# A change to a kernel

A Trainium2 kernel in Tile for eight cores. Each change is traced through the code before it is run; then its result is given, and at the end why.

## The reference

~~~python
import numpy as np
import jax
import jax.numpy as jnp
def _softmax(x, axis=-1):
    return jax.nn.softmax(x, axis=axis)
def _gelu(x):
    return jax.nn.gelu(x, approximate=True)
def _silu(x):
    return jax.nn.silu(x)
def _sigmoid(x):
    return jax.nn.sigmoid(x)
def _layernorm(x, axis=-1, eps=1e-05):
    m = jnp.mean(x, axis=axis, keepdims=True)
    v = jnp.var(x, axis=axis, keepdims=True)
    return (x - m) / jnp.sqrt(v + eps)
def _scatter_add(tgt, idx, src, axis=0):
    return tgt.at[idx].add(src)
def _segment_sum(src, seg, n):
    return jax.ops.segment_sum(src, seg, n)
kernel_name = 'mk_adj_preln_d1_adj_r2_e95156'
def setup_float32(seed: int=0):
    np.random.seed(seed)
    _w = jnp.asarray
    def _rec_inputs():
        import jax
        import jax.numpy as jnp
        _gk = jax.random.key(0)
        x = -0.0005207 + 1.001 * jax.random.normal(jax.random.fold_in(_gk, 1), (4096, 128), jnp.float32)
        _w = (1.0 + jnp.arange(4096, dtype=jnp.float32)) ** (-0.5)
        _w = _w / _w.mean()
        _pij = jnp.clip(0.000488281 * _w[:, None] * _w[None, :], 0.0, 1.0)
        _a = jax.random.uniform(jax.random.fold_in(_gk, 2), (4096, 4096)) < _pij
        _a = jnp.logical_or(_a, jnp.eye(4096, dtype=bool))
        _af = _a.astype(jnp.float32)
        _af = _af * jax.random.uniform(jax.random.fold_in(_gk, 3), (4096, 4096), jnp.float32, 0.05, 1)
        adj = _af
        return (x, adj)
    x, adj = _rec_inputs()
    def _L0_gnn_setup():
        import jax, jax.numpy as jnp
        import numpy as np
        N = 4096
        D = 128
        L = 3
        def _cxin_conv(x, a, eps, W, b):
            ax = a @ x
            h = ax + (1.0 + eps[0]) * ax
            for i in range(L):
                h = jax.nn.relu(h @ W[i].T + b[i])
            return h
        key = jax.random.key(0)
        ks = jax.random.split(key, 8)
        s = 1.0 / np.sqrt(D)
        return {'x1': jax.random.normal(ks[0], (N, D), jnp.float32), 'x2': jax.random.normal(ks[1], (N, D), jnp.float32), 'G1': jax.random.uniform(ks[2], (N, N), jnp.float32), 'G2': jax.random.uniform(ks[3], (N, N), jnp.float32), 'eps1': jnp.zeros((1,), jnp.float32), 'eps2': jnp.zeros((1,), jnp.float32), 'W1': jax.random.normal(ks[4], (L, D, D), jnp.float32) * s, 'b1': jnp.zeros((L, D), jnp.float32), 'W2': jax.random.normal(ks[5], (L, D, D), jnp.float32) * s, 'b2': jnp.zeros((L, D), jnp.float32), 'Wm': jax.random.normal(ks[6], (D, 2 * D), jnp.float32) * (1.0 / np.sqrt(2 * D)), 'bm': jnp.zeros((D,), jnp.float32)}
    _L0_gnn_all = _L0_gnn_setup()
    _L0_gnn_in = {k: v for k, v in _L0_gnn_all.items() if k in ('x2', 'eps1', 'eps2', 'W1', 'b1', 'W2', 'b2', 'Wm', 'bm')}
    del _L0_gnn_all
    return {'x': x, 'adj': adj, 'L0_gnn_x2': _L0_gnn_in['x2'], 'L0_gnn_eps1': _L0_gnn_in['eps1'], 'L0_gnn_eps2': _L0_gnn_in['eps2'], 'L0_gnn_W1': _L0_gnn_in['W1'], 'L0_gnn_b1': _L0_gnn_in['b1'], 'L0_gnn_W2': _L0_gnn_in['W2'], 'L0_gnn_b2': _L0_gnn_in['b2'], 'L0_gnn_Wm': _L0_gnn_in['Wm'], 'L0_gnn_bm': _L0_gnn_in['bm']}
def reference_float32(x, adj, L0_gnn_x2, L0_gnn_eps1, L0_gnn_eps2, L0_gnn_W1, L0_gnn_b1, L0_gnn_W2, L0_gnn_b2, L0_gnn_Wm, L0_gnn_bm):
    import jax
    import jax.numpy as jnp
    def _L0_gnn_ref(x1, x2, G1, G2, eps1, eps2, W1, b1, W2, b2, Wm, bm):
        import jax, jax.numpy as jnp
        import numpy as np
        N = 4096
        D = 128
        L = 3
        def _cxin_conv(x, a, eps, W, b):
            ax = a @ x
            h = ax + (1.0 + eps[0]) * ax
            for i in range(L):
                h = jax.nn.relu(h @ W[i].T + b[i])
            return h
        out1 = _cxin_conv(x1, G1, eps1, W1, b1)
        out2 = _cxin_conv(x2, G2, eps2, W2, b2)
        merged = jnp.concatenate((out1, out2), axis=1)
        return merged @ Wm.T + bm
    h = jnp.maximum(_layernorm(x, axis=-1), 0.0)
    x = x + _L0_gnn_ref(h, L0_gnn_x2, adj, adj, L0_gnn_eps1, L0_gnn_eps2, L0_gnn_W1, L0_gnn_b1, L0_gnn_W2, L0_gnn_b2, L0_gnn_Wm, L0_gnn_bm)
    return x
_drawn_inputs = setup_float32
def setup_float32(seed=0):
    import zlib
    import numpy as np
    out = dict(_drawn_inputs(seed))
    spreads = {'L0_gnn_b1': (0.0, 0.1), 'L0_gnn_b2': (0.0, 0.1), 'L0_gnn_bm': (0.0, 0.1)}
    factors = {}
    for name, (base, spread) in spreads.items():
        noise = np.random.default_rng([zlib.crc32(name.encode()), seed]).standard_normal(out[name].shape)
        drawn = base * np.exp(spread * noise) if base else spread * noise
        out[name] = jnp.asarray(drawn.astype(out[name].dtype))
    for name, factor in factors.items():
        out[name] = (out[name] * factor).astype(out[name].dtype)
    return out
def setup_inputs():
    return {k: jnp.asarray(v).astype(jnp.bfloat16) for k, v in setup_float32(0).items()}
def reference(**inputs):
    out = reference_float32(**{k: v.astype(jnp.float32) for k, v in inputs.items()})
    return jax.tree.map(lambda v: v.astype(jnp.bfloat16), out)
~~~

## The kernel

This version passes the check below.

~~~python
from contextlib import ExitStack
import concourse.bass as bass
from concourse import mybir
from concourse.libnrt import get_dma_mask_from_physical
from concourse.replica_groups import logical_to_physical_core_id
from concourse.masks import make_identity
BF = mybir.dt.bfloat16
F32 = mybir.dt.float32
ALU = mybir.AluOpType
ACTF = mybir.ActivationFunctionType
ENG = mybir.EngineType
KT = 16
R = 512
H = 2048
WARM = 14
CHUNKS = [(0, 2, 128), (256, 2, 128)]
def place(g):
    return 2 * (g % 2) + g // 2
def input_shard_spec():
    return {
        "adj": (None, "hbm"),
        "x": ("hbm", None),
        "L0_gnn_x2": ("hbm", None),
    }
def kernel(tc, ins, outs):
    nc = tc.nc
    x, adj, x2 = ins["x"], ins["adj"], ins["L0_gnn_x2"]
    W = [ins["L0_gnn_W1"], ins["L0_gnn_W2"]]
    B = [ins["L0_gnn_b1"], ins["L0_gnn_b2"]]
    EPS = [ins["L0_gnn_eps1"], ins["L0_gnn_eps2"]]
    Wm, bm = ins["L0_gnn_Wm"], ins["L0_gnn_bm"]
    out = outs[0]
    n_ = [t_ * p_ for _, t_, p_ in CHUNKS]
    with ExitStack() as es:
        sb = es.enter_context(tc.tile_pool(name="sb", bufs=1))
        ps = es.enter_context(tc.tile_pool(name="ps", bufs=1, space=bass.MemoryType.PSUM))
        es.enter_context(tc.manual_schedule())
        def st(shape, dt, name):
            return sb.tile(shape, dt, name=name, tag=name)
        def pt(shape, dt, name, tag, bufs):
            return ps.tile(shape, dt, name=name, tag=tag, bufs=bufs)
        xg = [st([128, 4, 128], BF, f"xg{g}") for g in range(4)]
        x2t = [st([128, 1, 1024], BF, f"x2t{h}") for h in range(2)]
        def rows(t, k0, n):
            return t[k0 * 128:(k0 + n) * 128, :].rearrange("(k p) d -> p k d", p=128)
        wr = [st([128, 3 - b, 128], BF, f"wr{b}") for b in range(2)]
        wmr = st([128, 256], BF, "wmr")
        sm = st([6, 128], BF, "sm")
        bmz = st([128, 128], BF, "bmz")
        epsz = [st([128, 1], BF, f"epsz{b}") for b in range(2)]
        xres = [st([p_, t_, 128], BF, f"xres{ch}") for ch, (_, t_, p_) in enumerate(CHUNKS)]
        for t in epsz:
            nc.vector.memset(t[:], 0.0)
        nc.vector.memset(bmz[:], 0.0)
        nc.sync.dma_start(out=xg[0][:], in_=rows(x, 0, 4))
        w0r = st([128, 128], BF, "w0r")
        nc.gpsimd.dma_start(out=w0r[:], in_=W[1][0])
        nc.scalar.preload_act_table(ACTF.Sqrt)
        ident = st([128, 128], BF, "ident")
        make_identity(nc, ident[:])
        def epsload(b):
            nc.gpsimd.dma_start(out=epsz[b][0:1, :], in_=EPS[b][:].rearrange("(o d) -> o d", o=1))
        epsload(1)
        def xload(g, i):
            nc.gpsimd.dma_start(out=xg[g][:, 2 * i:2 * i + 2], in_=rows(x, 4 * g + 2 * i, 2))
        def wload(b):
            nc.gpsimd.dma_start(out=wr[b][:], in_=W[b][b:3, :, :].rearrange("l o i -> (l o) i").rearrange(
                "(p r) i -> p r i", r=3 - b))
        xload(1, 0)
        def smload(b):
            nc.gpsimd.dma_start(out=sm[3 * b:3 * b + 3, :], in_=B[b][:, :])
        smload(0)
        wload(1)
        smload(1)
        epsload(0)
        order = [("t", 0), (0, 0, 2), (0, 2, 2), (1, 0, 4), (0, 4, 4), ("t", 1), (1, 4, 4),
                 (0, 8, 4), (0, 12, 4), (1, 8, 4), (1, 12, 4)]
        at = {pc_: st([128, pc_[2], R], BF, f"at{pc_[0]}_{pc_[1]}") for pc_ in order if len(pc_) == 3}
        for arm in tc.SwitchCoreId([ENG.SP], n=256):
            rank = arm.logical % 8
            g, p = rank // 2, rank % 2
            for pc_ in order:
                if pc_[0] == "t":
                    nc.sync.dma_start_transpose(out=x2t[pc_[1]][:], in_=x2[pc_[1] * 1024:(pc_[1] + 1) * 1024, :])
                else:
                    s, k0, nk = pc_
                    off = H * (p if s else 1 - p) + R * place(g)
                    nc.sync.dma_start_transpose(out=at[pc_][:], in_=adj[off:off + R, k0 * 128:(k0 + nk) * 128])
            for ch, (r0, t_, p_) in enumerate(CHUNKS):
                mine = R * place(g) + r0
                nc.sync.dma_start(out=xres[ch][:], in_=x[mine:mine + t_ * p_, :].rearrange("(p t) d -> p t d", t=t_))
            for c0, c1 in ((0, 32), (32, 64), (64, 128)):
                nc.sync.dma_start(out=bmz[0:1, c0:c1], in_=bm[c0:c1].rearrange("(o d) -> o d", o=1))
        pace = st([1, 16], BF, "pace")
        def after(i, t):
            nc.gpsimd.tensor_copy(out=pace[0:1, i:i + 1], in_=t[0:1, 0, 0:1])
        after(0, at[0, 0, 2])
        xload(1, 1)
        nc.gpsimd.remote_dma_hostgen_rebase()
        after(1, at[0, 2, 2])
        xload(2, 0)
        after(2, at[1, 0, 4])
        xload(2, 1)
        after(3, at[0, 4, 4])
        xload(3, 0)
        def late_loads():
            after(4, hg[1][:, 3:4])
            xload(3, 1)
            after(5, hg[2][:, 3:4])
            wload(0)
        def last_load():
            after(8, x2t[1])
            after(9, at[1, 4, 4])
            after(6, mv_[3][:, 3:4])
            nc.gpsimd.dma_start(out=wmr[:], in_=Wm[:, :])
        def atk(s, k):
            for (s_, k0, nk), t in at.items():
                if s_ == s and k0 <= k < k0 + nk:
                    return t[:, k - k0, :]
        junk = st([128, 512], BF, "junk")
        nc.vector.memset(junk[:], 0.0)
        ones = st([128, 128], BF, "ones")
        nc.vector.memset(ones[:], 0.0)
        nc.vector.memset(ones[0:1, :], 1.0)
        lneps = st([128, 1], F32, "lneps")
        nc.vector.memset(lneps[:], 1e-5)
        wp = pt([128, 256], F32, "warm", "acc12561", 1)
        def ramp(n):
            for _ in range(n):
                nc.tensor.matmul(wp[:], lhsT=junk[:, 0:128], rhs=junk[:, 0:256], start=True, stop=True)
        ramp(WARM)
        hg = [st([128, 4, 128], BF, f"hg{g}") for g in range(4)]
        rs_, mv_ = {}, {}
        def stats(g):
            xv = xg[g]
            stt = st([128, 4, 6], F32, f"stt{g}")
            mv = st([128, 4, 2], F32, f"mv{g}")
            rs = st([128, 4], F32, f"rs{g}")
            for k in range(4):
                nc.vector.bn_stats(out=stt[:, k, :], in_=xv[:, k, :])
            for k in range(4):
                nc.vector.bn_aggr(out=mv[:, k, :], in_=stt[:, k, :])
            nc.scalar.activation(out=rs[:], in_=mv[:, :, 1], func=ACTF.Sqrt, bias=lneps[:])
            rs_[g], mv_[g] = rs, mv
        def norm(g):
            xv, rs, mv = xg[g], rs_[g], mv_[g]
            nc.vector.reciprocal(rs[:], rs[:])
            nb = st([128, 4], F32, f"nb{g}")
            nc.vector.scalar_tensor_tensor(out=nb[:], in0=mv[:, :, 0], scalar=-1.0, in1=rs[:], op0=ALU.mult, op1=ALU.mult)
            for k in range(2):
                nc.vector.tensor_scalar(hg[g][:, k, :], xv[:, k, :], rs[:, k:k + 1], nb[:, k:k + 1],
                                        op0=ALU.mult, op1=ALU.add)
            nc.vector.tensor_scalar(hg[g][:, 0:2, :], hg[g][:, 0:2, :], 0.0, None, op0=ALU.max)
            for k in range(2, 4):
                nc.scalar.activation(out=hg[g][:, k, :], in_=xv[:, k, :], func=ACTF.Relu,
                                     bias=nb[:, k:k + 1], scale=rs[:, k:k + 1])
        x2s = [st([128, 4, 128], BF, f"x2s{g}") for g in range(4)]
        esc = st([128, 2], F32, "esc")
        w0t = st([128, 128], BF, "w0t")
        def scale(b):
            pe = pt([128, 1], F32, f"peps{b}", "acc12560", 1)
            nc.tensor.matmul(pe[:], lhsT=ones[:], rhs=epsz[b][:], start=True, stop=True)
            nc.scalar.activation(out=esc[:, b:b + 1], in_=pe[:], func=ACTF.Copy, bias=2.0)
        def start():
            p = pt([128, 128], BF, "pw0", "mlp", 2)
            nc.tensor.transpose(p[:], w0r[:], ident[:])
            nc.scalar.activation(out=w0t[:], in_=p[:], func=ACTF.Copy)
            scale(1)
        def flip(g):
            p = pt([128, 4, 128], F32, f"px{g}", "mlp", 2)
            for k in range(4):
                j = (4 * (g % 2) + k) * 128
                nc.tensor.matmul(p[:, k, :], lhsT=x2t[g // 2][:, 0, j:j + 128], rhs=w0t[:], start=True, stop=True)
            nc.scalar.activation(out=x2s[g][:], in_=p[:], func=ACTF.Copy, scale=esc[:, 1:2])
        stat = [[hg[k // 4][:, k % 4, :] for k in range(KT)], [x2s[k // 4][:, k % 4, :] for k in range(KT)]]
        acc = {}
        def main(s, b, ks, chunks=None):
            chunks = [(0, R)] if s == 0 else [(r0, n_[i]) for i, (r0, _, _) in enumerate(CHUNKS) if chunks in (None, i)]
            for r0, n in chunks:
                if (s, r0, b) not in acc:
                    acc[s, r0, b] = pt([128, n], F32, f"acc{s}{r0}{b}", f"acc{s}{r0}{b}", 1)
            for k in ks:
                for r0, n in chunks:
                    nc.tensor.matmul(acc[s, r0, b][:], lhsT=stat[b][k], rhs=atk(s, k)[:, r0:r0 + n],
                                     start=(k == 0), stop=(k == KT - 1 and (s, b) != (1, 1)))
        wt = st([128, 2, 3, 128], BF, "wt")
        wmt = st([128, 2, 128], BF, "wmt")
        bias = st([128, 6], F32, "bias")
        def last_weights():
            p = pt([128, 2, 128], BF, "pwm", "acc001", 1)
            for h in range(2):
                nc.tensor.transpose(p[:, h, :], wmr[:, h * 128:(h + 1) * 128], ident[:])
            nc.scalar.activation(out=wmt[:], in_=p[:], func=ACTF.Copy)
        def weights(b):
            p = pt([128, 6, 128], BF, f"pw{b}", "mlp", 2)
            n = 3 - b
            for r in range(n):
                nc.tensor.transpose(p[:, r, :], wr[b][:, r, :], ident[:])
            if b:
                nc.tensor.transpose(p[:, 5, 0:6], sm[:, :], ident[0:6, 0:6])
            nc.vector.tensor_copy(out=wt[:, b, b:3].rearrange("q l o -> q (l o)").rearrange("q (p r) -> q r p", r=n), in_=p[:, 0:n, :])
            if b:
                nc.vector.tensor_copy(out=bias[:], in_=p[:, 5, 0:6])
            else:
                nc.vector.tensor_scalar(wt[:, b, 0, :], wt[:, b, 0, :], esc[:, b:b + 1], None, op0=ALU.mult)
        part = [st([128, 2, 256], BF, f"part{h}") for h in range(2)]
        own = [st([128, n], BF, f"own{ch}") for ch, n in enumerate(n_)]
        def send_out(b):
            for h in range(2):
                dst, src = part[h][:, b, :], acc[0, 0, b][:, h * 256:(h + 1) * 256]
                if b == 0:
                    nc.scalar.activation(out=dst, in_=src, func=ACTF.Copy)
                else:
                    nc.vector.tensor_copy(out=dst, in_=src)
        start()
        ramp(2)
        stats(0)
        flip(0)
        ramp(3)
        norm(0)
        main(0, 1, range(0, 2))
        main(0, 0, range(0, 2))
        flip(1)
        main(0, 1, range(2, 4))
        main(0, 0, range(2, 4))
        scale(0)
        weights(1)
        stats(1)
        norm(1)
        main(1, 1, range(0, 4))
        main(1, 0, range(0, 4))
        main(0, 1, range(4, 8))
        flip(2)
        flip(3)
        main(0, 0, range(4, 8))
        stats(2)
        norm(2)
        late_loads()
        main(1, 1, range(4, 8))
        main(1, 0, range(4, 8))
        main(0, 0, range(8, 12))
        main(0, 1, range(8, 12))
        stats(3)
        last_load()
        norm(3)
        main(0, 1, range(12, 16))
        send_out(1)
        main(0, 0, range(12, 16))
        send_out(0)
        weights(0)
        main(1, 1, range(8, 12))
        main(1, 0, range(8, 12))
        recv = [st([128, 2, 256], BF, f"recv{h}") for h in range(2)]
        gat = [st([p_, 8, t_, 128], BF, f"gat{ch}") for ch, (_, t_, p_) in enumerate(CHUNKS)]
        with tc.collective(replica_groups=[list(range(8))],
                           shared_outs=[*(t[:] for t in recv), *(t[:, 1:8] for t in gat)], sems=6) as cc:
            for arm in tc.SwitchCoreId([ENG.Pool], n=256):
                base, rank, node = arm.logical - arm.logical % 8, arm.logical % 8, arm.node_id_4
                p0 = logical_to_physical_core_id(base + (rank ^ 1), node)
                for ch in range(2):
                    cc.remote_dma(recv[ch][:], part[ch][:], remote_sem=cc.sems[ch], pid=p0 % 8,
                                  routing_id=arm.pa.rid,
                                  dma_engine_mask=get_dma_mask_from_physical(int(arm) % 128, p0))
            for ch in range(2):
                cc.wait_inc(cc.sems[ch], 16, acquire=[recv[ch][:]])
            def evac(b, t, src, bi):
                if b == 0:
                    nc.scalar.activation(out=t, in_=src, func=ACTF.Relu, bias=bi)
                else:
                    nc.vector.tensor_scalar(t, src, bi, 0.0, op0=ALU.add, op1=ALU.max)
            cur = {}
            def own_out(ch):
                a = acc[1, CHUNKS[ch][0], 0]
                if ch == 0:
                    nc.scalar.activation(out=own[ch][:], in_=a[:], func=ACTF.Copy)
                else:
                    nc.vector.tensor_tensor(out=own[ch][:], in0=a[:], in1=recv[ch][:, 0, :], op=ALU.add)
            def tile(ch, l, b):
                return pt([128, n_[ch]], F32, f"pm{ch}{l}{b}", f"acc00{b}" if ch else "mlp", 1 if ch else 2)
            def recv_in(ch):
                nc.tensor.matmul(acc[1, CHUNKS[ch][0], 1][:], lhsT=ident[:], rhs=recv[ch][:, 1, :], start=False, stop=True)
            def h_out(ch, l, b, pm):
                t = st([128, n_[ch]], BF, f"h{ch}{l}{b}")
                evac(b, t[:], pm[:], bias[:, 3 * b + l:3 * b + l + 1])
                cur[ch, b] = t[:]
            def first(ch, b):
                if b:
                    h_out(ch, 0, 1, acc[1, CHUNKS[ch][0], 1])
                else:
                    pm = tile(ch, 0, 0)
                    if ch == 0:
                        nc.tensor.matmul(pm[:], lhsT=wt[:, 0, 0, :], rhs=recv[ch][:, 0, :], start=True, stop=False)
                    nc.tensor.matmul(pm[:], lhsT=wt[:, 0, 0, :], rhs=own[ch][:], start=(ch == 1), stop=True)
                    h_out(ch, 0, 0, pm)
            def layer(ch, l, bs=(1, 0)):
                for b in bs:
                    pm = tile(ch, l, b)
                    nc.tensor.matmul(pm[:], lhsT=wt[:, b, l, :], rhs=cur[ch, b], start=True, stop=True)
                    t = st([128, n_[ch]], BF, f"h{ch}{l}{b}")
                    evac(b, t[:], pm[:], bias[:, 3 * b + l:3 * b + l + 1])
                    cur[ch, b] = t[:]
            pf = {}
            def residual(ch):
                for t in range(CHUNKS[ch][1]):
                    p = pt([128, 128], F32, f"pf{ch}{t}", f"acc1{CHUNKS[ch][0]}{t}", 1)
                    nc.tensor.matmul(p[:], lhsT=ident[:], rhs=xres[ch][:, t, :], start=True, stop=False)
                    nc.tensor.matmul(p[:], lhsT=ones[:], rhs=bmz[:], start=False, stop=False)
                    pf[ch, t] = p
            def final(ch):
                t_ = CHUNKS[ch][1]
                for b in (1, 0):
                    for t in range(t_):
                        lt = cur[ch, b].rearrange("q (p t) -> q t p", t=t_)[:, t, :]
                        nc.tensor.matmul(pf[ch, t][:], lhsT=lt, rhs=wmt[:, b, :], start=False, stop=(b == 0))
                for t in range(t_):
                    if (ch == 0) ^ t:
                        nc.scalar.activation(out=gat[ch][:, 0, t, :], in_=pf[ch, t][:], func=ACTF.Copy)
                    else:
                        nc.vector.tensor_copy(out=gat[ch][:, 0, t, :], in_=pf[ch, t][:])
            main(1, 0, range(12, KT), 0)
            own_out(0)
            main(1, 1, range(12, KT), 0)
            main(1, 0, range(12, 14), 1)
            recv_in(0)
            first(0, 1)
            first(0, 0)
            main(1, 0, range(14, KT), 1)
            own_out(1)
            last_weights()
            main(1, 1, range(12, 14), 1)
            layer(0, 1)
            main(1, 1, range(14, KT), 1)
            recv_in(1)
            first(1, 1)
            first(1, 0)
            layer(0, 2)
            residual(0)
            layer(1, 1)
            final(0)
            layer(1, 2)
            residual(1)
            final(1)
            for h in range(2):
                nc.gpsimd.memset(part[h][0:1, 0, 0:1], 0.0)
            def slot(r):
                return 4 * (r % 2) + place(r // 2)
            for arm in tc.SwitchCoreId([ENG.Pool, ENG.SP, ENG.Activation], n=256):
                base, rank, node = arm.logical - arm.logical % 8, arm.logical % 8, arm.node_id_4
                phys = [logical_to_physical_core_id(base + k, node) for k in range(8)]
                masks = [get_dma_mask_from_physical(phys[k], phys[0]) for k in range(8)]
                engines = [bin(m).count("1") for m in masks]
                near = [k for k in range(1, 8) if engines[k] == max(engines[1:])]
                far = [k for k in range(1, 8) if k not in near]
                if {slot(k) for k in near} != {2, 4, 6}:
                    near, far = list(range(1, 8)), []
                if rank == 0:
                    def store(ch, blocks, eng=nc.sync):
                        r0, t_, p_ = CHUNKS[ch]
                        dst = out[:, :].rearrange("(k r) d -> k r d", k=8)[blocks, r0:r0 + t_ * p_, :]
                        eng.dma_start(out=dst.rearrange("k (p t) d -> p k (t d)", t=t_),
                                          in_=gat[ch][:, blocks].rearrange("p k t d -> p k (t d)"))
                    def arrived(ch, i):
                        ranks = (near, far)[i]
                        if ranks:
                            cc.wait_inc(cc.sems[2 + 2 * ch + i], sum(engines[k] for k in ranks),
                                        acquire=[gat[ch][:, slot(k)] for k in ranks])
                    own_, even, odd = slice(0, 1), slice(2, 8, 2), slice(1, 8, 2)
                    store(0, own_)
                    arrived(0, 0)
                    store(0, even)
                    store(1, own_, nc.scalar)
                    arrived(0, 1)
                    store(0, odd)
                    arrived(1, 0)
                    store(1, even)
                    arrived(1, 1)
                    store(1, odd)
                else:
                    for ch in range(len(CHUNKS)):
                        if rank in far:
                            nc.gpsimd.tensor_copy(out=pace[0:1, 7:8], in_=gat[ch][0:1, 0, 1, 0:1])
                        cc.remote_dma(
                            gat[ch][:, slot(rank)], gat[ch][:, 0], remote_sem=cc.sems[2 + 2 * ch + (rank in far)],
                            pid=phys[0] % 8, routing_id=arm.pa.rid, dma_engine_mask=masks[rank])
~~~

## The check

Each version is built for the chip and then run in the instruction-level simulator with its race detector on. The run must end, and the outputs must be finite and agree with the reference within bounds. A version can fail by a data race, a semaphore race, a deadlock, NaN or inf, wrong values, a read of memory that it has not written, or a refusal by the build. The simulator fills memory that was never written with NaN and refuses most reads of bytes that still belong to an earlier tile. Tile gives a tile its slot at its first write; tiles of one tag take their slots in the order in which the code first writes them, while other ready work may be reordered; a deadlock over slots is found when the kernel is built. The race detector takes semaphore waits and drains, with what follows from them, as order. Queue order serves between TensorE's matmuls and transposes, except in the row-tile case below; on another engine it does not order a compute instruction's write after an earlier compute instruction's read, whatever the distance. It also counts as data races, when nothing orders them, two engines on one PSUM bank and 32-partition quadrant, reads included; two matmuls from different row tiles of one tiling mode into one bank and quadrant; and two Pool instructions in which different Q7 cores both read or both write the same 16 partitions, the cores being counted from each operand's start partition. A wait on an engine's compute instruction covers its earlier compute instructions. Most reads of SBUF or PSUM bytes last written under another tensor's name are refused, padding included.

## Change 1, to the kernel above

~~~diff
--- before.py
+++ after.py
@@ -265,9 +265,9 @@
                 cc.wait_inc(cc.sems[ch], 16, acquire=[recv[ch][:]])
             def evac(b, t, src, bi):
                 if b == 0:
-                    nc.scalar.activation(out=t, in_=src, func=ACTF.Relu, bias=bi)
-                else:
-                    nc.vector.tensor_scalar(t, src, bi, 0.0, op0=ALU.add, op1=ALU.max)
+                    nc.scalar.activation(out=t, in_=src, func=ACTF.Relu)
+                else:
+                    nc.vector.tensor_scalar(t, src, 0.0, None, op0=ALU.max)
             cur = {}
             def own_out(ch):
                 a = acc[1, CHUNKS[ch][0], 0]
~~~

### Trace

1. The diff has one hunk with two edits, both in `evac`.
 - In the `b == 0` branch, `nc.scalar.activation(..., func=ACTF.Relu, bias=bi)` loses `bias=bi`.
 - In the `else` branch, `nc.vector.tensor_scalar(t, src, bi, 0.0, op0=ALU.add, op1=ALU.max)` becomes a single max with 0.0.
 - No tag, shape, bank, slot or semaphore is named differently. The only buffer whose reads change is `bias` [128, 6] F32.

2. First edit: is the operand form legal? `src` is a PSUM F32 tile and `t` is an SBUF BF tile [128, 256]. The Trainium skill gives ScalarE as `func(scale * in + bias)`, with reads and writes of both memories. A Copy without a bias already stands in `flip` and `own_out`. Without a bias the result is relu(src). This closes as legal.

3. Second edit: `tensor_scalar(t, src, 0.0, None, op0=ALU.max)` has the form of `nc.vector.tensor_scalar(hg[g][:, 0:2, :], hg[g][:, 0:2, :], 0.0, None, op0=ALU.max)` in `norm`. One PSUM input, an immediate and an SBUF bf16 output are legal on VectorE. The result is max(src, 0).

4. Who calls `evac`? `h_out` covers layer 0, and `layer` covers l = 1 and l = 2.
 - First trip: `first(0, 1)` takes acc[1, 0, 1], writes h001 and passes `bias[:, 3:4]`.
 - Middle trip: `layer(0, 1)` passes columns 4 and 1.
 - Last trip: `layer(1, 2)` passes columns 5 and 2.
 - All twelve evacuations (2 chunks x 3 layers x 2 branches) receive `bi` and now ignore it.

5. Did the dropped read carry a needed order? `bias` is written in `weights(1)` by `nc.vector.tensor_copy(out=bias[:], in_=p[:, 5, 0:6])`. The ACT evacuation waited on that copy through `bias`. The later user of the PSUM slot behind `pw1` (tag "mlp") must wait for that copy's read, but that dependence comes from the copy's access to `p`, not from `bias`. Each `evac` still reads `pm` after its matmul and writes `t` before the next layer's matmul, and Tile tracks those tiles. No wait on another buffer hangs on `bi`. This closes.

6. Does `bias` now have a writer and no reader? Yes. The tag "bias" has one tile and one slot, so no later tile waits for its release. `sm` is still filled by `smload` and read by the transpose `p[:, 5, 0:6]`, so its six rows stay written before use. No deadlock and no unwritten read follows.

7. Does the bias arrive by any other road? `residual` adds `bmz`, which holds `bm` only. `recv_in` adds the peer's partial sum. `own_out` adds the peer's sum for chunk 1. The matmuls with `wt` carry only the weights, and `esc` carries 2 + eps. No line besides the old `evac` adds L0_gnn_b1 or L0_gnn_b2. They are lost altogether.

8. Are those biases zero? `_L0_gnn_setup` gives `jnp.zeros((L, D))`, which would make the edit harmless. The second `setup_float32` overrides it: `spreads = {'L0_gnn_b1': (0.0, 0.1), 'L0_gnn_b2': (0.0, 0.1), ...}`. With base 0.0 the value is `spread * noise`, a normal draw of deviation 0.1. So all 768 values are nonzero in practice, and the reference computes `relu(h @ W[i].T + b[i])`.

9. How large is the effect?
 - A row of adj has on average about 3 entries with mean square about 0.35. After the factor 2, the first preactivations have deviation roughly 1.4 (h) to 2 (x2).
 - Each relu halves the mean square and W preserves it, so third preactivations are near 0.7 to 1.
 - The missing 0.1 enters three times. At the third preactivation the parts are about 0.1, 0.07 and 0.05, together about 0.13.
 - After the last relu about 0.09 remains. `Wm`, scaled by 1/sqrt(256) over 256 columns, keeps this size, so output errors are near 0.09 rms.
 - The output, with residual x of deviation 1, is about 1.2 rms. That is some 7 to 8 per cent, an order above bf16 rounding at 2^-9. The values stay finite. The numeric bounds are not printed, which leaves some doubt, but the error is systematic on every row.

10. Weighing: synchronisation, slots and legality close in steps 2 to 6. One certain fault remains: on every schedule the three layers of both branches omit their biases, which the inputs draw as nonzero. The forecast is finite output that differs from the reference beyond the bounds.

Verdict before the run: it gives wrong values (chance of passing: 6 in 100).

### Result

The version gave wrong values.

~~~text
AssertionError: relative error 7.521196e-02 > 2e-2
assert 0.0752119615649225 < 0.02
~~~

## Trying a fix

Steps 7 and 8 found this fault: `evac` drops `L0_gnn_b1` and `L0_gnn_b2`. Relative error 7.521196e-02 against the limit 2e-2 agrees with step 9. The repair supplies each bias in PSUM by a matmul, so both evacuations stay without a bias operand.

~~~diff
--- before.py
+++ after.py
@@ -187,4 +187,5 @@
         wmt = st([128, 2, 128], BF, "wmt")
         bias = st([128, 6], F32, "bias")
+        biasw = st([128, 6, 256], BF, "biasw")
         def last_weights():
             p = pt([128, 2, 128], BF, "pwm", "acc001", 1)
@@ -202,4 +203,6 @@
             if b:
                 nc.vector.tensor_copy(out=bias[:], in_=p[:, 5, 0:6])
+                for c in range(6):
+                    nc.vector.tensor_scalar(biasw[:, c, :], junk[:, 0:256], bias[:, c:c + 1], None, op0=ALU.add)
             else:
                 nc.vector.tensor_scalar(wt[:, b, 0, :], wt[:, b, 0, :], esc[:, b:b + 1], None, op0=ALU.mult)
@@ -265,4 +268,5 @@
                 cc.wait_inc(cc.sems[ch], 16, acquire=[recv[ch][:]])
             def evac(b, t, src, bi):
+                nc.tensor.matmul(src, lhsT=ident[:], rhs=bi, start=False, stop=True)
                 if b == 0:
                     nc.scalar.activation(out=t, in_=src, func=ACTF.Relu)
@@ -279,8 +283,8 @@
                 return pt([128, n_[ch]], F32, f"pm{ch}{l}{b}", f"acc00{b}" if ch else "mlp", 1 if ch else 2)
             def recv_in(ch):
-                nc.tensor.matmul(acc[1, CHUNKS[ch][0], 1][:], lhsT=ident[:], rhs=recv[ch][:, 1, :], start=False, stop=True)
+                nc.tensor.matmul(acc[1, CHUNKS[ch][0], 1][:], lhsT=ident[:], rhs=recv[ch][:, 1, :], start=False, stop=False)
             def h_out(ch, l, b, pm):
                 t = st([128, n_[ch]], BF, f"h{ch}{l}{b}")
-                evac(b, t[:], pm[:], bias[:, 3 * b + l:3 * b + l + 1])
+                evac(b, t[:], pm[:], biasw[:, 3 * b + l, :])
                 cur[ch, b] = t[:]
             def first(ch, b):
@@ -291,12 +295,12 @@
                     if ch == 0:
                         nc.tensor.matmul(pm[:], lhsT=wt[:, 0, 0, :], rhs=recv[ch][:, 0, :], start=True, stop=False)
-                    nc.tensor.matmul(pm[:], lhsT=wt[:, 0, 0, :], rhs=own[ch][:], start=(ch == 1), stop=True)
+                    nc.tensor.matmul(pm[:], lhsT=wt[:, 0, 0, :], rhs=own[ch][:], start=(ch == 1), stop=False)
                     h_out(ch, 0, 0, pm)
             def layer(ch, l, bs=(1, 0)):
                 for b in bs:
                     pm = tile(ch, l, b)
-                    nc.tensor.matmul(pm[:], lhsT=wt[:, b, l, :], rhs=cur[ch, b], start=True, stop=True)
+                    nc.tensor.matmul(pm[:], lhsT=wt[:, b, l, :], rhs=cur[ch, b], start=True, stop=False)
                     t = st([128, n_[ch]], BF, f"h{ch}{l}{b}")
-                    evac(b, t[:], pm[:], bias[:, 3 * b + l:3 * b + l + 1])
+                    evac(b, t[:], pm[:], biasw[:, 3 * b + l, :])
                     cur[ch, b] = t[:]
             pf = {}
~~~

`ident` times a bias column repeated over 256 columns adds exactly that bias to each PSUM group before its relu, in all twelve evacuations. The inputs are bf16, so `biasw` loses nothing. It costs 3072 bytes per partition. No PSUM tag or slot is new, and the added matmuls follow their groups in queue order. The small remaining risk is the operand form or the order of the instructions; a pass is likely. Chance of passing: 91 in 100.

The patched version passed the check.

The pass confirms that the twelve added matmuls bring the omitted terms back. It does not test the `stop` flag edits alone, and the patched version was not run on a chip. The patch cures the fault and keeps both evacuations without a bias operand. It gives up `biasw`, six VectorE instructions that fill it, and TensorE work before each relu. Restoring the operand in `evac` would also mend it, but would undo the change.

## Why change 1 failed

The rule that decides the case comes from the reference's `relu(h @ W[i].T + b[i])` and from the last definition of the inputs, `spreads`: a nonzero term has to be added once, before each relu. Before the change, the operand `bi` in both branches of `evac` did this. A chip would give the same wrong result, because the missing addition is arithmetic in the code; a chip run was not run.

The trace in hindsight. Steps 7 and 8 decided it. Recounted: 2 x 3 x 2 = 12 evacuations and 2 x 3 x 128 = 768 bias values. Per chunk, the columns are 3 and 0 for layer 0, then 4 and 1, then 5 and 2.

Step 9 put the error at "some 7 to 8 per cent", which the run bore out. Against 2^-9 it is about 38 times as large.

The result settles the doubt left there over the unprinted bounds, since the error is more than three times the limit. No second fault appeared once the biases were back: the patched version passed.

To carry over. When an edit drops a bias or similar operand, follow the test inputs to their last definition: a zero in an inner setup may be overwritten by a later one. Then check whether any other line still adds the term.
